# A change to a kernel

A Trainium2 kernel in Tile for eight cores. Each change is traced through the code before it is run; then its result is given, and at the end why.

## The reference

~~~python
import numpy as np
import jax
import jax.numpy as jnp
def _softmax(x, axis=-1):
    return jax.nn.softmax(x, axis=axis)
def _gelu(x):
    return jax.nn.gelu(x, approximate=True)
def _silu(x):
    return jax.nn.silu(x)
def _sigmoid(x):
    return jax.nn.sigmoid(x)
def _layernorm(x, axis=-1, eps=1e-05):
    m = jnp.mean(x, axis=axis, keepdims=True)
    v = jnp.var(x, axis=axis, keepdims=True)
    return (x - m) / jnp.sqrt(v + eps)
def _scatter_add(tgt, idx, src, axis=0):
    return tgt.at[idx].add(src)
def _segment_sum(src, seg, n):
    return jax.ops.segment_sum(src, seg, n)
kernel_name = 'mk_sandwich_d1_jaxref_r4_e4b3e1'
def setup_float32(seed: int=0):
    np.random.seed(seed)
    _w = jnp.asarray
    def _L0_attn_setup():
        import jax, jax.numpy as jnp
        import numpy as np
        LN_EPS = 1e-05
        U_T = 1.0
        key = jax.random.key(0)
        B, L, D, H = (2, 512, 256, 16)
        dk = D // H
        ks = jax.random.split(key, 4)
        x = jax.random.normal(ks[0], (B, L, D), jnp.float32)
        W_qkv = jax.random.normal(ks[1], (3 * D, D), jnp.float32) / np.sqrt(D)
        W_o = jax.random.normal(ks[2], (D, D), jnp.float32) / np.sqrt(D)
        W_LTM = jax.random.normal(ks[3], (H, dk, dk), jnp.float32) * 0.5
        return {'x': x, 'W_qkv': W_qkv, 'W_o': W_o, 'W_LTM': W_LTM, 'V_gs': jnp.zeros((H,), jnp.float32), 'V_T0': jnp.zeros((H,), jnp.float32), 'beta_tau': jnp.ones((H,), jnp.float32), 'beta_gm': jnp.ones((H,), jnp.float32) * 0.1, 'C_ch': jnp.ones((H,), jnp.float32), 'gamma': jnp.ones((H,), jnp.float32) * 0.1, 'alpha_ppd': jnp.ones((1,), jnp.float32), 'IC_threshold': jnp.ones((1,), jnp.float32)}
    _L0_attn_in = _L0_attn_setup()
    def _L0_ffn_setup():
        import jax, jax.numpy as jnp
        import numpy as np
        import math
        BETA = 0.9
        THRESHOLD = 1.0
        NUM_STEPS = 5
        ALPHA = 2.0
        @jax.custom_vjp
        def spike_fn(u):
            return (u > 0).astype(u.dtype)
        def _spike_fwd(u):
            return (spike_fn(u), u)
        def _spike_bwd(u, g):
            s = jnp.pi / 2.0 * ALPHA * u
            return (g * (ALPHA / 2.0) / (1.0 + s * s),)
        spike_fn.defvjp(_spike_fwd, _spike_bwd)
        key = jax.random.key(0)
        k1, k2, k3 = jax.random.split(key, 3)
        n_embd = 256
        x = jax.random.normal(k1, (4, 512, n_embd), dtype=jnp.float32)
        W_fc = jax.random.normal(k2, (4 * n_embd, n_embd), dtype=jnp.float32) / math.sqrt(n_embd)
        W_proj = jax.random.normal(k3, (n_embd, 4 * n_embd), dtype=jnp.float32) / math.sqrt(4 * n_embd)
        return {'x': x, 'W_fc': W_fc, 'W_proj': W_proj}
    _L0_ffn_in = _L0_ffn_setup()
    _d = {'L0_attn_x': _L0_attn_in['x'], 'L0_attn_W_qkv': _L0_attn_in['W_qkv'], 'L0_attn_W_o': _L0_attn_in['W_o'], 'L0_attn_W_LTM': _L0_attn_in['W_LTM'], 'L0_attn_V_gs': _L0_attn_in['V_gs'], 'L0_attn_V_T0': _L0_attn_in['V_T0'], 'L0_attn_beta_tau': _L0_attn_in['beta_tau'], 'L0_attn_beta_gm': _L0_attn_in['beta_gm'], 'L0_attn_C_ch': _L0_attn_in['C_ch'], 'L0_attn_gamma': _L0_attn_in['gamma'], 'L0_attn_alpha_ppd': _L0_attn_in['alpha_ppd'], 'L0_attn_IC_threshold': _L0_attn_in['IC_threshold'], 'L0_ffn_W_fc': _L0_ffn_in['W_fc'], 'L0_ffn_W_proj': _L0_ffn_in['W_proj']}
    _x0 = _d['L0_attn_x']
    _d['L0_attn_x'] = jax.random.normal(jax.random.fold_in(jax.random.key(0), 1), (8, 512, 256), dtype=_x0.dtype)
    del _x0
    return _d
def reference_float32(L0_attn_x, L0_attn_W_qkv, L0_attn_W_o, L0_attn_W_LTM, L0_attn_V_gs, L0_attn_V_T0, L0_attn_beta_tau, L0_attn_beta_gm, L0_attn_C_ch, L0_attn_gamma, L0_attn_alpha_ppd, L0_attn_IC_threshold, L0_ffn_W_fc, L0_ffn_W_proj):
    def _L0_attn_ref(x, W_qkv, W_o, W_LTM, V_gs, V_T0, beta_tau, beta_gm, C_ch, gamma, alpha_ppd, IC_threshold):
        import jax, jax.numpy as jnp
        import numpy as np
        LN_EPS = 1e-05
        U_T = 1.0
        B, L, D = x.shape
        H, dk, _ = W_LTM.shape
        qkv = (x @ W_qkv.T).reshape(B, L, 3, H, dk)
        q, k, v = (qkv[:, :, 0], qkv[:, :, 1], qkv[:, :, 2])
        mu = k.mean(-1, keepdims=True)
        var = ((k - mu) ** 2).mean(-1, keepdims=True)
        k = (k - mu) / jnp.sqrt(var + LN_EPS)
        V_norm = (V_gs[:, None, None] - V_T0[:, None, None] + W_LTM) / U_T
        sp = jax.nn.softplus(V_norm)
        g_ch = beta_tau[:, None, None] * sp
        retention = jnp.exp(-g_ch / C_ch[:, None, None])
        G = beta_gm[:, None, None] * sp * jax.nn.sigmoid(V_norm)
        sign_mask = jnp.tanh(alpha_ppd * (g_ch - IC_threshold))
        coef = gamma[:, None, None] * sign_mask * G
        qL = jnp.moveaxis(q, 1, 0)
        kL = jnp.moveaxis(k, 1, 0)
        vL = jnp.moveaxis(v, 1, 0)
        def step(F, qkv_t):
            q_t, k_t, v_t = qkv_t
            hebbian = jnp.einsum('bhd,bhe->bhde', v_t, k_t)
            F = retention * F + coef * hebbian
            y_t = jnp.einsum('bhde,bhe->bhd', W_LTM + F, q_t)
            return (F, y_t)
        F0 = jnp.zeros((B, H, dk, dk), x.dtype)
        _, yL = jax.lax.scan(step, F0, (qL, kL, vL))
        y = jnp.moveaxis(yL, 0, 1).reshape(B, L, D)
        return y @ W_o.T
    def _L0_ffn_ref(x, W_fc, W_proj):
        import jax, jax.numpy as jnp
        import numpy as np
        import math
        BETA = 0.9
        THRESHOLD = 1.0
        NUM_STEPS = 5
        ALPHA = 2.0
        @jax.custom_vjp
        def spike_fn(u):
            return (u > 0).astype(u.dtype)
        def _spike_fwd(u):
            return (spike_fn(u), u)
        def _spike_bwd(u, g):
            s = jnp.pi / 2.0 * ALPHA * u
            return (g * (ALPHA / 2.0) / (1.0 + s * s),)
        spike_fn.defvjp(_spike_fwd, _spike_bwd)
        h = jnp.square(jax.nn.relu(jnp.einsum('bsd,fd->bsf', x, W_fc)))
        y = jnp.einsum('bsf,df->bsd', h, W_proj)
        def step(mem, _):
            reset = jax.lax.stop_gradient(spike_fn(mem - THRESHOLD))
            mem_new = BETA * mem + y - reset * THRESHOLD
            spk = spike_fn(mem_new - THRESHOLD)
            return (mem_new, spk)
        mem0 = jnp.zeros_like(y)
        _, spks = jax.lax.scan(step, mem0, None, length=NUM_STEPS)
        return jnp.sum(spks, axis=0) / NUM_STEPS
    x = L0_attn_x
    x = x + _layernorm(_L0_attn_ref(_layernorm(x, axis=-1), L0_attn_W_qkv, L0_attn_W_o, L0_attn_W_LTM, L0_attn_V_gs, L0_attn_V_T0, L0_attn_beta_tau, L0_attn_beta_gm, L0_attn_C_ch, L0_attn_gamma, L0_attn_alpha_ppd, L0_attn_IC_threshold), axis=-1)
    x = x + _layernorm(_L0_ffn_ref(_layernorm(x, axis=-1), L0_ffn_W_fc, L0_ffn_W_proj), axis=-1)
    return x
_drawn_inputs = setup_float32
def setup_float32(seed=0):
    import zlib
    import numpy as np
    out = dict(_drawn_inputs(seed))
    spreads = {'L0_attn_V_gs': (0.0, 2.0),
     'L0_attn_V_T0': (0.0, 2.0),
     'L0_attn_beta_tau': (1.0, 0.6),
     'L0_attn_beta_gm': (0.10000000149011612, 0.6),
     'L0_attn_C_ch': (1.0, 0.6),
     'L0_attn_gamma': (0.10000000149011612, 0.6)}
    factors = {}
    for name, (base, spread) in spreads.items():
        noise = np.random.default_rng([zlib.crc32(name.encode()), seed]).standard_normal(out[name].shape)
        drawn = base * np.exp(spread * noise) if base else spread * noise
        out[name] = jnp.asarray(drawn.astype(out[name].dtype))
    for name, factor in factors.items():
        out[name] = (out[name] * factor).astype(out[name].dtype)
    return out
def setup_inputs():
    return {k: jnp.asarray(v).astype(jnp.bfloat16) for k, v in setup_float32(0).items()}
def reference(**inputs):
    out = reference_float32(**{k: v.astype(jnp.float32) for k, v in inputs.items()})
    return jax.tree.map(lambda v: v.astype(jnp.bfloat16), out)
~~~

## The kernel

This version passes the check below.

~~~python
import ml_dtypes
import numpy as np
from concourse import mybir
from concourse.replica_groups import CoreAddress, get_dma_mask_from_physical, logical_to_physical_core_id
F32, F16, BF16 = mybir.dt.float32, mybir.dt.float16, mybir.dt.bfloat16
ALU = mybir.AluOpType
ACT = mybir.ActivationFunctionType
EPS = 1e-5
SCALE = 256.0
def input_shard_spec():
    eight = ("core_a", "core_b", "hbm")
    return {"L0_attn_x": (eight, None, None), "L0_ffn_W_fc": (eight, None), "L0_ffn_W_proj": (None, eight)}
def _spike_thresholds(beta=0.9, threshold=1.0, steps=5):
    f = np.float32
    def count(y):
        mem, n = f(0), 0
        for _ in range(steps):
            reset = f(1.0) if mem - f(threshold) > 0 else f(0.0)
            mem = f(f(f(beta) * mem) + y) - f(reset * f(threshold))
            n += int(mem - f(threshold) > 0)
        return n
    res = []
    for k in range(1, steps + 1):
        lo, hi = f(0), f(4)
        while True:
            mid = f((np.float64(lo) + np.float64(hi)) / 2)
            if mid <= lo or mid >= hi:
                break
            if count(mid) >= k:
                hi = mid
            else:
                lo = mid
        res.append(float(lo))
    return res
def _constants():
    p = np.arange(128)
    eye = np.eye(128)
    blk = (p[:, None] // 16 == p[None, :] // 16).astype(np.float64)
    perm = np.zeros((128, 128))
    perm[p, (p % 16) * 8 + p // 16] = 1
    ind = (p[:, None] % 16 == np.arange(16)[None, :]).astype(np.float64)
    mh = (p[:, None] // 16 == np.arange(8)[None, :]).astype(np.float64)
    sel = np.zeros((128, 4, 128))
    for g in range(2):
        sel[g * 8 + p % 8, g, p] = 1
        sel[g * 8 + p // 16, 2 + g, p] = 1
    cb = np.concatenate([eye, eye - blk / 16, blk / 16, perm, ind, mh], 1)
    dl, h = np.meshgrid(np.arange(4), np.arange(8), indexing="ij")
    me = ((p[:, None, None] // 8 % 4 == dl) & (p[:, None, None] % 8 == h)).reshape(128, 32)
    ch = np.concatenate([eye, np.repeat(me, 16, axis=1), mh], 1)
    cen = (np.eye(256) - 1 / 256).reshape(2, 128, 256).transpose(1, 0, 2).reshape(128, 512)
    return (cb.astype(ml_dtypes.bfloat16), sel[:16].reshape(16, 512).astype(ml_dtypes.bfloat16),
            ch.astype(np.float16), cen.astype(ml_dtypes.bfloat16))
ORDER = """
Qp0 kx0 XEa0 XEb1 rp4 E00 rpE rc5p q0 E01 rc7p k0 C00 Vp1 rc1p XEb0 Kp1 C01 rc3p XEa1 E20 rc0p U00v ks1 E10 K03p U01v
C20 P00 rc2p K02v K01p P01 C10 U20v E11 rc6p S0 P20 v1 U10p E21 C11 pb prb G0 kv1 C21 E41 kl1 U11v rc4p E40 kx1 P10
U21p thA C40 P11 k1 Qp1 S1 thE Y0 C41 P21 U40v q1 U41p E31 S2 wop E30 C31 tf G1 P40 C30 E50 U31p P41 G2 C50 E51 C51
E61 U30v U50p cfA C61 P30 E70 wf P31 U51v XR E60 S3 U61p wo C60 S4 R0 XB R1 U60v FB G3 P60 woc P50 C70 Z03 P51 G4 K00p
R3 z03 r03 U70p Z02 S5 A03 E71 z02 Z00 C71 P61 r02 K10v R2 S6 z00 U71p A02 Z01 z01 r00 P70 r01 A00 G5 A01 Z10 y0 K12p
P71 z10 Y1 G6 K11p R4 K13p r10 Z11 R6 S7 z11 A10 Z13 R5 r11 z13 G7 A11 Z12 z12 r13 R7 r12 A13 A12 y1
"""
def kernel(tc, ins, outs):
    nc = tc.nc
    x_in, out = ins["L0_attn_x"], outs[0]
    theta = _spike_thresholds()
    cb_np, sel_np, ch_np, cen_np = _constants()
    cb_d = nc.inline_tensor(cb_np, name="const_bf")
    sel_d = nc.inline_tensor(sel_np, name="const_sel")
    ch_d = nc.inline_tensor(ch_np, name="const_fp")
    cen_d = nc.inline_tensor(cen_np, name="const_cen")
    v, s, pe, gp = nc.vector, nc.scalar, nc.tensor, nc.gpsimd
    E = mybir.EngineType
    with (
        tc.sbuf_pool(name="res", bufs=1) as res,
        tc.sbuf_pool(name="wk", bufs=3) as wk,
        tc.sbuf_pool(name="w2", bufs=2) as w2,
        tc.sbuf_pool(name="w4", bufs=4) as w4,
    ):
      with (
        tc.psum_pool(name="pev", bufs=2) as pev,
        tc.psum_pool(name="pp", bufs=2) as pp,
        tc.psum_pool(name="ps", bufs=1) as ps,
        tc.psum_pool(name="py", bufs=1) as py,
      ):
        s.preload_act_table_set("natural_log_exp_and_others")
        def T(shape, dt, name):
            return res.tile(shape, dt, name=name)
        def bank(name="sm", dt=F32, shape=None):
            pool = {"sm": ps, "P": pp, "y": py, "ev": pev}[name]
            return pool.tile([128] + list(shape or [512]), dt, name=name)
        def ev():
            return pev.tile([128, 2, 512], F32, name="ev")
        zz = T([128, 512], F16, "zz")
        v.memset(zz[:], 0.0)
        xb = T([128, 4, 256], BF16, "xb")
        xv = x_in[:, :, :].rearrange("o (c j) d -> c (o j) d", j=4)
        wqkv = T([128, 6, 256], BF16, "wqkv")
        wqv = ins["L0_attn_W_qkv"][:, :].rearrange("(b p) d -> p b d", p=128)
        cb = T([128, cb_np.shape[1]], BF16, "cb")
        selt = T([16, 512], BF16, "selt")
        ch = T([128, ch_np.shape[1]], F16, "ch")
        cen = T([128, 2, 256], BF16, "cen")
        wn = T([128, 2, 16], BF16, "wn")
        pr = [T([16, 4], BF16, f"pr{i}") for i in range(2)]
        wo = T([128, 2, 256], BF16, "wo")
        wfl = T([128, 4, 128], BF16, "wfl")
        def param(eng, i):
            n = ["V_gs", "V_T0", "beta_tau", "C_ch", "beta_gm", "gamma", "alpha_ppd", "IC_threshold"][i]
            src = ins["L0_attn_" + n][:].rearrange("(h o) -> h o", o=1)
            eng.dma_start(out=pr[i // 4][:, i % 4 : i % 4 + 1], in_=src if i < 6 else src.broadcast_to([16, 1]))
        nc.sync.dma_start(out=xb[:, 0:2], in_=xv[:, 0:2])
        s.dma_start(out=xb[:, 2:4], in_=xv[:, 2:4])
        gp.dma_start(out=wn[:], in_=ins["L0_attn_W_LTM"][:, :, :].rearrange("(g h) d e -> (h d) g e", g=2))
        nc.sync.dma_start(out=wqkv[:, 2:6], in_=wqv[:, 2:6])
        param(gp, 2)
        param(s, 0)
        nc.sync.dma_start(out=cb[:], in_=cb_d[:, :])
        param(gp, 3)
        param(s, 1)
        nc.sync.dma_start(out=selt[:], in_=sel_d[:, :])
        nc.sync.dma_start(out=ch[:], in_=ch_d[:, :])
        param(gp, 4)
        param(gp, 5)
        nc.sync.dma_start(out=wqkv[:, 0:2], in_=wqv[:, 0:2])
        param(nc.sync, 6)
        param(nc.sync, 7)
        nc.sync.dma_start(out=wfl[:, 0:2], in_=ins["L0_ffn_W_fc"][:, :].rearrange("p (b d) -> p b d", b=2))
        nc.sync.dma_start(out=wfl[:, 2:4], in_=ins["L0_ffn_W_proj"][:, :].rearrange("(b p) d -> p b d", p=128))
        nc.sync.dma_start(out=wo[:], in_=ins["L0_attn_W_o"][:, :].rearrange("(b p) d -> p b d", p=128))
        nc.sync.dma_start(out=cen[:], in_=cen_d[:, :].rearrange("p (k d) -> p k d", k=2))
        identb, mcen, j16, permc, ind, mhb = (
            cb[:, 0:128], cb[:, 128:256], cb[:, 256:384], cb[:, 384:512], cb[:, 512:528], cb[:, 528:536])
        sel = selt[:].rearrange("p (q m) -> p q m", q=4)
        identh, mexp, mhh = ch[:, 0:128], ch[:, 128:640], ch[:, 640:648]
        XR = T([128, 4, 2, 4, 4, 4, 8], F16, "XR")
        rd = T([128, 4, 2, 16], F16, "rd")
        rp = T([128, 5, 2, 16], F32, "rp")
        rc4 = [T([128, 4, 128], F32, f"rc4_{u}") for u in range(8)]
        every = [T([128, 7, 256], BF16, f"every{j}") for j in range(4)]
        mine = [T([128, 256], BF16, f"mine{j}") for j in range(4)]
        wfp = T([128, 4, 128], F16, "wfp")
        wfT8 = T([128, 8, 512], F16, "wfT8")
        cc_ctx = tc.collective(replica_groups=[list(range(8))], shared_outs=[e[:] for e in every] + [wfT8[:]], sems=5)
        cc = cc_ctx.__enter__()
        order = tc.manual_schedule(engines={E.PE, E.DVE, E.Activation, E.Pool})
        order.__enter__()
        gp.memset(rd[:, 3], 1.0)
        gp.memset(rp[:, 0], 1.0)
        for t in rc4:
            gp.memset(t[:, :, 0:1], 0.0)
        mh = T([128, 8], F32, "mh")
        gp.tensor_copy(mh[:], mhb)
        def rstd_of(var, name, n, eps=EPS, scale=1.0):
            t = w2.tile([128, n], F32, name="ln_" + name)
            s.activation(t[:], var, ACT.Ln, bias=eps, scale=scale)
            r = w2.tile([128, n], F32, name="rs_" + name)
            s.activation(r[:], t[:], ACT.Exp, scale=-0.5)
            return r
        def warm(n):
            w = ev()
            for _ in range(n):
                pe.matmul(w[:, 0], zz[:, 0:128], zz[:], start=True, stop=True)
        warm(9)
        st1 = T([128, 4, 6], F32, "st1")
        mv1 = T([128, 4, 2], F32, "mv1")
        rs1 = [None, None]
        for h in range(2):
            for j in (2 * h, 2 * h + 1):
                v.bn_stats(st1[:, j, :], xb[:, j, :])
            for j in (2 * h, 2 * h + 1):
                v.bn_aggr(mv1[:, j, :], st1[:, j, :])
            rs1[h] = rstd_of(mv1[:, 2 * h : 2 * h + 2, 1], "l1", 2)
        wqT = T([128, 2, 256], F16, "wqT")
        wkT = T([128, 2, 256], F16, "wkT")
        wvT = T([128, 2, 2, 16, 8], F16, "wvT")
        tk = bank(shape=[2, 256])
        for kt in range(2):
            for g in range(2):
                pe.matmul(tk[:, kt, g * 128 : (g + 1) * 128], wqkv[:, 2 + g, kt * 128 : (kt + 1) * 128], mcen, start=True, stop=True)
        s.copy(wkT[:], tk[:])
        bd = T([128, 2, 8, 16], BF16, "bd")
        for g in range(2):
            gp.tensor_tensor(
                bd[:, g], mhb.unsqueeze(2).broadcast_to([128, 8, 16]), wn[:, g].unsqueeze(1).broadcast_to([128, 8, 16]), op=ALU.mult)
        gp.memset(XR[:].rearrange("p j g q l m h -> p (j g q l m h)").bitcast(mybir.dt.uint32), 0)
        xn = T([128, 4, 256], F16, "xn")
        xnT = T([128, 2, 4, 128], F16, "xnT")
        tps = []
        for h in range(2):
            tps.append(bank("P", F16, [2, 2, 128]))
            for j in (2 * h, 2 * h + 1):
                v.tensor_scalar(xn[:, j, :], xb[:, j, :], mv1[:, j, 0:1], rs1[h][:, j % 2 : j % 2 + 1], op0=ALU.subtract, op1=ALU.mult)
                for kt in range(2):
                    pe.transpose(tps[h][:, kt, j % 2, :], xn[:, j, kt * 128 : (kt + 1) * 128], identh)
            s.copy(xnT[:, :, 2 * h : 2 * h + 2, :], tps[h][:])
            if h == 0:
                tv = bank("ev", BF16, [4, 128])
                for kt in range(2):
                    for g in range(2):
                        pe.transpose(tv[:, kt * 2 + g, :], wqkv[:, 4 + g, kt * 128 : (kt + 1) * 128], identb)
        s.copy(wvT[:].rearrange("p k g d h -> p (k g) d h"), tv[:].rearrange("p k (h d) -> p k d h", h=8))
        nm1 = T([128, 4], F32, "nm1")
        def per_head(dst, t):
            for i in range(4):
                pe.matmul(dst[:, i // 2, (i % 2) * 8 : (i % 2) * 8 + 4], sel[:, i, :], t[:], start=True, stop=True)
        pv_ps = bank(shape=[6, 16])
        pe.matmul(pv_ps[:, 0:2, :], permc, wn[:], start=True, stop=True)
        for g in range(2):
            pe.matmul(pv_ps[:, 2 + g, :], bd[:, g].rearrange("p h e -> p (h e)"), ind, start=True, stop=True)
        per_head(pv_ps[:, 4:6, :], pr[0])
        pvs = T([128, 6, 16], F32, "pvs")
        v.tensor_copy(pvs[:, 0:4], pv_ps[:, 0:4])
        v.tensor_copy(pvs[:, 4:6].rearrange("p a (b i) -> p a b i", i=8)[:, :, :, 0:4], pv_ps[:, 4:6].rearrange("p a (b i) -> p a b i", i=8)[:, :, :, 0:4])
        pv = pvs[:, 0:4, :]
        prm = pvs[:, 4:6, :].rearrange("p a (b i) -> p (a b) i", i=8)
        def project(lhs, t):
            for kt in range(2):
                pe.matmul(t, lhs(kt), xnT[:, kt].rearrange("p j c -> p (j c)"), start=kt == 0, stop=kt == 1)
        q16 = [T([128, 512], F16, f"q16_{g}") for g in range(2)]
        k16 = [T([128, 512], F16, f"k16_{g}") for g in range(2)]
        v16 = [T([128, 512], F16, f"v16_{g}") for g in range(2)]
        ksq = [T([128, 512], BF16, f"ksq_{g}") for g in range(2)]
        kps = [None, None]
        def b16(ap):
            return ap.broadcast_to([128, 4, 16])
        def b2(i):
            return prm[:, 2:4, i : i + 1].broadcast_to([128, 2, 16])
        def bb(i):
            return prb[:, :, i : i + 1].broadcast_to([128, 2, 16])
        kps[0] = bank("y")
        project(lambda kt: wkT[:, kt, 0:128], kps[0][:])
        s.activation(ksq[0][:], kps[0][:], ACT.Square)
        dv = T([128, 4, 1], F32, "dv")
        v.tensor_tensor(dv[:], prm[:, :, 0:1], prm[:, :, 1:2], op=ALU.subtract)
        V4 = T([128, 4, 16], F32, "V4")
        v.tensor_tensor(V4[:], pv, b16(dv[:]), op=ALU.add)
        ab = T([128, 4, 16], F32, "ab")
        v.scalar_tensor_tensor(ab[:], V4[:], -1.0, V4[:], op0=ALU.mult, op1=ALU.max)
        s.activation(ab[:], ab[:], ACT.Exp, scale=-1.0)
        s.activation(ab[:], ab[:], ACT.Ln, bias=1.0)
        nbt = T([128, 4, 1], F32, "nbt")
        v.reciprocal(nbt[:], prm[:, :, 3:4])
        v.scalar_tensor_tensor(nbt[:], prm[:, :, 2:3], -1.0, nbt[:], op0=ALU.mult, op1=ALU.mult)
        wB = T([128, 2, 16], F16, "wB")
        XW = T([128, 2, 16, 8], F16, "XW")
        gp.tensor_scalar(wB[:], pv[:, 2:4, :], SCALE, None, op0=ALU.mult)
        gp.tensor_tensor(
            XW[:].rearrange("p g d h -> p (g d) h"), wB[:].rearrange("p g d -> p (g d)").unsqueeze(2).broadcast_to([128, 32, 8]),
            mhh.unsqueeze(1).broadcast_to([128, 32, 8]), op=ALU.mult)
        gp.tensor_scalar(nm1[:], mv1[:, :, 0], -1.0, None, op0=ALU.mult)
        vp0 = bank("P")
        project(lambda kt: wvT[:, kt, 0].rearrange("p d h -> p (d h)"), vp0[:])
        tq = bank(dt=BF16, shape=[2, 256])
        for kt in range(2):
            for g in range(2):
                pe.transpose(tq[:, kt, g * 128 : (g + 1) * 128], wqkv[:, g, kt * 128 : (kt + 1) * 128], identb)
        v.tensor_copy(v16[0][:], vp0[:])
        v.tensor_copy(wqT[:], tq[:])
        kl = [None, None]
        def k_var(g, name):
            kv = bank(name)
            pe.matmul(kv[:], j16, ksq[g][:], start=True, stop=True)
            return kv
        def k_ln(g, kv):
            kl[g] = w2.tile([128, 512], F32, name="kl")
            s.activation(kl[g][:], kv[:], ACT.Ln, bias=EPS)
        k_ln(0, k_var(0, "P"))
        sp = T([128, 4, 16], F32, "sp")
        v.scalar_tensor_tensor(sp[:], V4[:], 0.0, ab[:], op0=ALU.max, op1=ALU.add)
        lnr = T([128, 4, 16], F32, "lnr")
        v.tensor_tensor(lnr[:], sp[:], b16(nbt[:]), op=ALU.mult)
        for j in range(3):
            s.activation(rd[:, j], lnr[:, 0:2], ACT.Exp, scale=float(3 - j))
        XE = [[T([128, 4, n, 16], F16, f"XE{g}{i}") for i, n in enumerate((8, 24))] for g in range(2)]
        prb = T([128, 2, 4], F32, "prb")
        sg = T([128, 2, 16], F32, "sg")
        th = T([128, 2, 16], F32, "th")
        gb = T([128, 2, 1], F32, "gb")
        cf = T([128, 2, 16], F32, "cf")
        CR = T([128, 5, 2, 16], F32, "CR")
        XB = T([128, 4, 2, 16, 8], F16, "XB")
        woT = T([128, 2, 256], F16, "woT")
        y16 = [T([128, 512], F16, f"y16_{g}") for g in range(2)]
        bk, ves, Us, Ps, Gs, qks, z16s, r16s, Ss = ({} for _ in range(9))
        def build_xe(g, i):
            n = (8, 24)[i]
            m = slice(0, 8) if i == 0 else slice(8, 32)
            v.tensor_tensor(
                XE[g][i][:],
                mexp.rearrange("p (m e) -> p m e", e=16)[:, m].unsqueeze(1).broadcast_to([128, 4, n, 16]),
                rd[:, :, g].unsqueeze(2).broadcast_to([128, 4, n, 16]),
                op=ALU.mult,
            )
        def copy_bank(dst, key):
            s.copy(dst, bk[key][:])
        def pb():
            bk["pb"] = bank(shape=[2, 16])
            per_head(bk["pb"], pr[1])
        def prb_copy():
            v.tensor_copy(prb[:], bk["pb"][:, 1].rearrange("p (b i) -> p b i", i=8)[:, :, 0:4])
        def th_arg():
            v.tensor_tensor(sg[:], V4[:, 2:4], sp[:, 2:4], op=ALU.subtract)
            v.tensor_tensor(th[:], sp[:, 2:4], b2(2), op=ALU.mult)
            v.tensor_tensor(th[:], th[:], bb(3), op=ALU.subtract)
            v.tensor_tensor(th[:], th[:], bb(2), op=ALU.mult)
            v.tensor_single_scalar(th[:], th[:], 30.0, op=ALU.min)
        def th_exp():
            s.activation(sg[:], sg[:], ACT.Exp)
            s.activation(th[:], th[:], ACT.Exp, scale=2.0)
        def r_power(w):
            s.activation(rp[:, w], lnr[:, 2:4], ACT.Exp, scale=float(w))
        def coef():
            v.scalar_tensor_tensor(gb[:], prb[:, :, 0:1], SCALE, prb[:, :, 1:2], op0=ALU.mult, op1=ALU.mult)
            v.tensor_scalar_add(th[:], th[:], 1.0)
            v.tensor_tensor(cf[:], sp[:, 2:4], sg[:], op=ALU.mult)
            v.reciprocal(th[:], th[:])
            v.tensor_tensor(cf[:], cf[:], gb[:].broadcast_to([128, 2, 16]), op=ALU.mult)
            v.tensor_scalar(th[:], th[:], -2.0, 1.0, op0=ALU.mult, op1=ALU.add)
            v.tensor_tensor(cf[:], cf[:], th[:], op=ALU.mult)
            v.tensor_tensor(CR[:], rp[:], cf[:].unsqueeze(1).broadcast_to([128, 5, 2, 16]), op=ALU.mult)
        def build_xr():
            for h in range(8):
                s.activation(
                    XR[:].rearrange("p j g q l m h -> p (j g q) (l m) h")[:, :, 0:16:5, h],
                    CR[:, 1:5].rearrange("p w g (q l) -> p (w g q) l", l=4), ACT.Copy, scale=mh[:, h : h + 1])
        def build_xb():
            for h in range(8):
                s.activation(
                    XB[:].rearrange("p l g d h -> p (l g d) h")[:, :, h],
                    CR[:, 0:4].rearrange("p l g d -> p (l g d)"), ACT.Copy, scale=mh[:, h : h + 1])
        def build_rc4(u, on_pool):
            g, dl = divmod(u, 4)
            src = rp[:, 4, g].rearrange("p (q l) -> p q l", l=4)[:, :, dl : dl + 1].broadcast_to([128, 4, 127])
            (gp.tensor_copy if on_pool else s.copy)(rc4[u][:, :, 1:128], src)
        def proj(key, name, lhs):
            bk[key] = bank(name)
            project(lhs, bk[key][:])
        def k_square(g):
            s.activation(ksq[g][:], bk["K", g][:], ACT.Square)
        def k_exp(g):
            s.activation(kl[g][:], kl[g][:], ACT.Exp, scale=-0.5)
        def k_norm(g):
            v.tensor_tensor(k16[g][:], bk["K", g][:], kl[g][:], op=ALU.mult)
        def expand(u, i):
            g, dl = divmod(u, 4)
            e = bk["E", u, i] = ev()
            w, m = (XE[g][0], 0) if dl == 0 else (XE[g][1], dl * 8 - 8)
            for j in range(4):
                for q in (2 * i, 2 * i + 1):
                    pe.matmul(
                        e[:, q % 2, j * 128 : (j + 1) * 128],
                        w[q * 32 : (q + 1) * 32, j, m : m + 8].rearrange("p h e -> p (h e)"),
                        v16[g][q * 32 : (q + 1) * 32, j * 128 : (j + 1) * 128],
                        start=True, stop=True)
        def expand_copy(u, i):
            ves[u, i] = wk.tile([128, 2, 512], F16, name="ve", bufs=6)
            s.copy(ves[u, i][:], bk["E", u, i][:])
        def outer(u, i, on_pool):
            Us[u, i] = wk.tile([128, 2, 512], F16, name="U", bufs=7)
            (gp if on_pool else v).tensor_tensor(
                Us[u, i][:], ves[u, i][:], k16[u // 4][:].unsqueeze(1).broadcast_to([128, 2, 512]), op=ALU.mult)
        def state_mm(u, i):
            if u not in Ps:
                Ps[u] = bank("P")
            seg = Ps[u][:, i * 256 : (i + 1) * 256].rearrange("p (q c) -> p q c", q=2)
            pe.matmul(seg[:, :, 0], identh, zz[:, 0:2], start=True, stop=True, skip_group_check=True)
            for j in range(4):
                pe.matmul(
                    seg[:, :, 1:128], identh, Us[u, i][:, :, j * 128 : j * 128 + 127], start=j == 0, stop=j == 3,
                    skip_group_check=True)
        def scan(u):
            Ss[u] = wk.tile([128, 512], F16, name="S")
            v.tensor_tensor_scan(Ss[u][:], rc4[u][:].rearrange("p q c -> p (q c)"), Ps[u][:], 0.0, op0=ALU.mult, op1=ALU.add)
        def query(u):
            Gs[u] = wk.tile([128, 4, 4, 128], F16, name="G", bufs=3)
            v.tensor_tensor(
                Gs[u][:], Ss[u][:].rearrange("p (q c) -> p q c", q=4).unsqueeze(2).broadcast_to([128, 4, 4, 128]),
                q16[u // 4][:].rearrange("p (j c) -> p j c", j=4).unsqueeze(1).broadcast_to([128, 4, 4, 128]), op=ALU.mult)
        def readout(u):
            g, dl = divmod(u, 4)
            for j in range(4):
                for q in range(4):
                    pe.matmul(
                        bk["Y", g][q * 32 : (q + 1) * 32, j * 128 : (j + 1) * 128],
                        XR[:, j, g, q, dl].rearrange("p m h -> p (m h)"),
                        Gs[u][:, q, j, :], start=False, stop=dl == 3, skip_group_check=True)
        def lag_qk(g, l, on_pool):
            n = (4 - l) * 128
            qks[g, l] = wk.tile([128, 512], F16, name="qk")
            (gp if on_pool else v).tensor_tensor(qks[g, l][:, 0:n], q16[g][:, l * 128 : 512], k16[g][:, 0:n], op=ALU.mult)
        def lag_z(g, l):
            n = (4 - l) * 128
            bk["Z", g, l] = bank()
            pe.matmul(bk["Z", g, l][:, 0:n], XB[:, l, g].rearrange("p d h -> p (d h)"), qks[g, l][:, 0:n], start=True, stop=True)
        def lag_copy(g, l):
            n = (4 - l) * 128
            z16s[g, l] = wk.tile([128, 512], F16, name="z16")
            s.copy(z16s[g, l][:, 0:n], bk["Z", g, l][:, 0:n])
        def lag_r(g, l):
            n = (4 - l) * 128
            r16s[g, l] = wk.tile([128, 512], F16, name="r16")
            v.tensor_tensor(r16s[g, l][:, 0:n], z16s[g, l][:, 0:n], v16[g][:, 0:n], op=ALU.mult)
        def lag_acc(g, l):
            pe.matmul(bk["Y", g][:, l * 128 : 512], identh, r16s[g, l][:, 0 : 512 - l * 128], start=False, stop=False, skip_group_check=True)
        def open_y(g):
            bk["Y", g] = bank("y")
            pe.matmul(bk["Y", g][:], XW[:, g].rearrange("p d h -> p (d h)"), q16[g][:], start=True, stop=False, skip_group_check=True)
        def close_y(g):
            for h in range(2):
                sl = slice(h * 256, (h + 1) * 256)
                s.activation(y16[g][:, sl], bk["Y", g][:, sl], ACT.Copy, scale=1.0 / SCALE)
        wop = T([128, 4, 16, 8], BF16, "wop")
        def wo_t():
            to = bk["wo"] = bank(shape=[2, 256])
            for g in range(2):
                for b in range(2):
                    pe.matmul(
                        to[:, g, :], wop[:, b * 2 + g].rearrange("p d h -> p (d h)"), cen[:, b, :],
                        start=b == 0, stop=b == 1)
        def ffn_t():
            bk["tf"] = bank(dt=BF16, shape=[4, 128])
            for b in range(4):
                pe.transpose(bk["tf"][:, b, :], wfl[:, b, :], identb)
        def ffn_bcast():
            inc = cc.remote_dma_broadcast_einops(
                wfT8[:], wfp[:].rearrange("p b f -> p (b f)"), remote_sem=cc.sems[4], repeat="R p f -> S p R f")
            cc.wait_inc(cc.sems[4], inc, acquire=[wfT8[:]])
        bk["K", 0] = kps[0]
        pieces = {
            "pb": pb, "prb": prb_copy, "thA": th_arg, "thE": th_exp, "cfA": coef, "XR": build_xr, "XB": build_xb,
            "rp4": lambda: r_power(4), "rpE": lambda: [r_power(w) for w in (1, 2, 3)],
            "wop": lambda: s.copy(wop[:], wo[:].rearrange("p b (g h d) -> p (b g) d h", g=2, h=8)),
            "wo": wo_t, "woc": lambda: copy_bank(woT[:], "wo"), "tf": ffn_t, "wf": lambda: copy_bank(wfp[:], "tf"), "FB": ffn_bcast,
            "kv1": lambda: bk.__setitem__("kv", k_var(1, "sm")), "kl1": lambda: k_ln(1, bk["kv"]),
            "Kp1": lambda: proj(("K", 1), "y", lambda kt: wkT[:, kt, 128:256]),
            "Vp1": lambda: proj(("V", 1), "sm", lambda kt: wvT[:, kt, 1].rearrange("p d h -> p (d h)")),
            "v1": lambda: copy_bank(v16[1][:], ("V", 1)), "ks1": lambda: k_square(1),
        }
        for g in range(2):
            pieces |= {
                f"Qp{g}": lambda g=g: proj(("Q", g), "sm", lambda kt: wqT[:, kt, g * 128 : (g + 1) * 128]),
                f"q{g}": lambda g=g: copy_bank(q16[g][:], ("Q", g)), f"kx{g}": lambda g=g: k_exp(g), f"k{g}": lambda g=g: k_norm(g),
                f"XEa{g}": lambda g=g: build_xe(g, 0), f"XEb{g}": lambda g=g: build_xe(g, 1),
                f"Y{g}": lambda g=g: open_y(g), f"y{g}": lambda g=g: close_y(g)}
            for l in range(4):
                pieces |= {
                    f"K{g}{l}{e}": lambda g=g, l=l, e=e: lag_qk(g, l, e == "p") for e in "pv"} | {
                    f"{n}{g}{l}": lambda f=f, g=g, l=l: f(g, l)
                    for n, f in (("Z", lag_z), ("z", lag_copy), ("r", lag_r), ("A", lag_acc))}
        for u in range(8):
            pieces |= {f"{n}{u}": lambda f=f, u=u: f(u) for n, f in (("S", scan), ("G", query), ("R", readout))}
            pieces |= {f"rc{u}{e}": lambda u=u, e=e: build_rc4(u, e == "p") for e in "pa"}
            for i in range(2):
                pieces |= {f"{n}{u}{i}": lambda f=f, u=u, i=i: f(u, i) for n, f in (("E", expand), ("C", expand_copy), ("P", state_mm))}
                pieces |= {f"U{u}{i}{e}": lambda u=u, i=i, e=e: outer(u, i, e == "p") for e in "pv"}
        for name in ORDER.split():
            pieces[name]()
        order.__exit__(None, None, None)
      with (
        tc.psum_pool(name="pa", bufs=4) as pa,
        tc.psum_pool(name="ph", bufs=2) as ph,
        tc.psum_pool(name="pb", bufs=2) as pb,
      ):
        order = tc.manual_schedule(engines={E.PE})
        order.__enter__()
        w8 = wfT8[:].rearrange("p r (b f) -> p r b f", b=4)
        st = [{} for _ in range(4)]
        def sumsq(src, name, bias=None):
            a = w4.tile([128, 1], F32, name="ss" + name)
            junk = w4.tile([128, 256], F16, name="junk")
            s.activation(junk[:], src, ACT.Square, bias=0.0 if bias is None else bias, accum_out=a[:])
            return a
        def t0(j):
            op = st[j]["op"] = pa.tile([128, 256], F32, name="pa")[:]
            for g in range(2):
                pe.matmul(op, y16[g][:, j * 128 : (j + 1) * 128], woT[:, g, :], start=g == 0, stop=g == 1)
            st[j]["rs"] = rstd_of(sumsq(op, "a")[:], f"a{j}", 1, scale=1 / 256)
        def t1(j):
            x2 = st[j]["x2"] = w4.tile([128, 256], F32, name="x2")
            v.scalar_tensor_tensor(x2[:], st[j]["op"], st[j]["rs"][:], xb[:, j, :], op0=ALU.mult, op1=ALU.add)
            st[j]["rsb"] = rstd_of(sumsq(x2[:], "b", nm1[:, j : j + 1])[:], f"b{j}", 1, scale=1 / 256)
        def t2(j):
            xf = w4.tile([128, 256], F16, name="xf")
            tp = pb.tile([128, 2, 128], F16, name="pb")
            v.tensor_scalar(xf[:], st[j]["x2"][:], mv1[:, j, 0:1], st[j]["rsb"][:], op0=ALU.subtract, op1=ALU.mult)
            for kt in range(2):
                pe.transpose(tp[:, kt, :], xf[:, kt * 128 : (kt + 1) * 128], identh)
            xfT = st[j]["xfT"] = w4.tile([128, 2, 128], F16, name="xfT")
            v.tensor_copy(xfT[:], tp[:])
        def t3(j):
            h16 = st[j]["h16"] = w4.tile([128, 8, 128], F16, name="h16")
            hr = w2.tile([128, 8, 128], F16, name="hr")
            for half in range(2):
                hp = ph.tile([128, 4, 128], F32, name="ph")
                sl = slice(4 * half, 4 * half + 4)
                for f in range(4):
                    for kt in range(2):
                        pe.matmul(hp[:, f, :], w8[:, 4 * half + f, kt, :], st[j]["xfT"][:, kt, :], start=kt == 0, stop=kt == 1)
                s.activation(hr[:, sl], hp[:], ACT.Relu)
                (v if half else gp).tensor_tensor(h16[:, sl], hr[:, sl], hr[:, sl], op=ALU.mult)
        def t4(j):
            yp = pb.tile([128, 2, 128], F32, name="pb")
            for dk in range(2):
                for n, f in enumerate((4, 5, 6, 7, 0, 1, 2, 3)):
                    pe.matmul(yp[:, dk, :], w8[:, f, 2 + dk, :], st[j]["h16"][:, f, :], start=n == 0, stop=n == 7)
            yf = st[j]["yf"] = w4.tile([128, 256], F16, name="yf")
            s.copy(yf[:], yp[:].rearrange("p k c -> p (k c)"))
        def t5(j):
            cnt = st[j]["cnt"] = pa.tile([128, 256], F32, name="pa")[:]
            cmp = w2.tile([128, 5, 256], BF16, name="cmp")
            acc = w4.tile([128, 2, 256], BF16, name="acc")
            def spike(k):
                v.tensor_single_scalar(cmp[:, k], st[j]["yf"][:], theta[k], op=ALU.is_gt)
            spike(0)
            spike(1)
            gp.tensor_tensor(acc[:, 0], cmp[:, 0], cmp[:, 1], op=ALU.add)
            spike(2)
            spike(3)
            spike(4)
            v.tensor_tensor(acc[:, 1], cmp[:, 2], cmp[:, 3], op=ALU.add)
            v.tensor_tensor(acc[:, 1], acc[:, 1], cmp[:, 4], op=ALU.add)
            for n in (1, 0):
                for dk in range(2):
                    pe.matmul(cnt, acc[:, n, dk * 128 : (dk + 1) * 128], cen[:, dk, :], start=n == 1 and dk == 0, stop=n == 0 and dk == 1)
        def t6(j):
            rsc = rstd_of(sumsq(st[j]["cnt"], "c")[:], f"c{j}", 1, eps=25.0 * EPS, scale=1 / 256)
            v.scalar_tensor_tensor(mine[j][:], st[j]["cnt"], rsc[:], st[j]["x2"][:], op0=ALU.mult, op1=ALU.add)
        ov = out[:, :, :].rearrange("r (c j) d -> c j r d", j=4)
        def send(j):
            for arm in tc.SwitchCoreId([E.Pool, E.SP], n=128):
                rank = arm.logical % 8
                chip = [logical_to_physical_core_id(arm.logical - rank + r, arm // 128) for r in range(8)]
                masks = [get_dma_mask_from_physical(p, chip[0]) for p in chip]
                root = CoreAddress.from_physical(chip[0])
                if rank:
                    cc.remote_dma(
                        every[j][:, rank - 1, :], mine[j][:], remote_sem=cc.sems[j],
                        pid=root.pnc, routing_id=root.rid, dma_engine_mask=masks[rank])
                else:
                    cc.wait_inc(cc.sems[j], sum(m.bit_count() for m in masks[1:]), acquire=[every[j][:]])
                    nc.sync.dma_start(out=ov[:, j, 0], in_=mine[j][:])
                    nc.sync.dma_start(out=ov[:, j, 1:8], in_=every[j][:])
        for j in range(4):
            t0(j)
        w = ph.tile([128, 512], F32, name="ph")
        for _ in range(10):
            pe.matmul(w[:], zz[:, 0:128], zz[:], start=True, stop=True)
        for f, j in (
            (t1, 0), (t1, 1), (t2, 0), (t1, 2), (t2, 1), (t1, 3), (t3, 0), (t2, 2), (t3, 1), (t2, 3), (t4, 0), (t3, 2), (t4, 1),
            (t5, 0), (t3, 3), (t6, 0), (t4, 2), (t5, 1), (t6, 1), (t4, 3), (t5, 2), (t6, 2), (t5, 3), (t6, 3)):
            f(j)
            if f is t6:
                send(j)
        order.__exit__(None, None, None)
        cc_ctx.__exit__(None, None, None)
~~~

## The check

Each version is built for the chip and then run in the instruction-level simulator with its race detector on. The run must end, and the outputs must be finite and agree with the reference within bounds. A version can fail by a data race, a semaphore race, a deadlock, NaN or inf, wrong values, a read of memory that it has not written, or a refusal by the build. The simulator fills memory that was never written with NaN and refuses most reads of bytes that still belong to an earlier tile. Tile gives a tile its slot at its first write; tiles of one tag take their slots in the order in which the code first writes them, while other ready work may be reordered; a deadlock over slots is found when the kernel is built. The race detector takes semaphore waits and drains, with what follows from them, as order. Queue order serves between TensorE's matmuls and transposes, except in the row-tile case below; on another engine it does not order a compute instruction's write after an earlier compute instruction's read, whatever the distance. It also counts as data races, when nothing orders them, two engines on one PSUM bank and 32-partition quadrant, reads included; two matmuls from different row tiles of one tiling mode into one bank and quadrant; and two Pool instructions in which different Q7 cores both read or both write the same 16 partitions, the cores being counted from each operand's start partition. A wait on an engine's compute instruction covers its earlier compute instructions. Most reads of SBUF or PSUM bytes last written under another tensor's name are refused, padding included.

## Change 1, to the kernel above

~~~diff
--- before.py
+++ after.py
@@ -58,6 +58,12 @@
 E61 U30v U50p cfA C61 P30 E70 wf P31 U51v XR E60 S3 U61p wo C60 S4 R0 XB R1 U60v FB G3 P60 woc P50 C70 Z03 P51 G4 K00p
 R3 z03 r03 U70p Z02 S5 A03 E71 z02 Z00 C71 P61 r02 K10v R2 S6 z00 U71p A02 Z01 z01 r00 P70 r01 A00 G5 A01 Z10 y0 K12p
 P71 z10 Y1 G6 K11p R4 K13p r10 Z11 R6 S7 z11 A10 Z13 R5 r11 z13 G7 A11 Z12 z12 r13 R7 r12 A13 A12 y1
+"""
+ORDER2 = """
+T0 pre T1 s0 c0 warm l0 c1 s1 T2 m0 l1 c2 s2 n0 x1 l2 d0 m2 X1 m1 n2 x0 n1 d2 t0 X0 d1 T3 x2 f0a t1 s3 c3 F00 X2 f1a
+F01 l3 r00 m3 F10 x3 r01 F11 h00w X3 r10 h01w t2 Y00 r11 f2v Y01 h10w n3 h11w F21 y0 d3 Y11 a0 r21 b0 t3 p0 F20 f3a
+Y10 r20 h21w F30 y1 h20w C0 r30 a1 Y20 b1 p1 q0 F31 e0 Y21 M0 r31 h30w C1 N0 y2 h31w Y30 q1 a2 e1 Y31 b2 p2 y3 M1 C2
+a3 N1 b3 q2 p3 e2 M2 C3 N2 q3 e3 M3 N3
 """
 def kernel(tc, ins, outs):
     nc = tc.nc
@@ -457,74 +463,113 @@
             pieces[name]()
         order.__exit__(None, None, None)
       with (
-        tc.psum_pool(name="pa", bufs=4) as pa,
-        tc.psum_pool(name="ph", bufs=2) as ph,
+        tc.psum_pool(name="pa", bufs=3) as pa,
+        tc.psum_pool(name="ph", bufs=3) as ph,
         tc.psum_pool(name="pb", bufs=2) as pb,
       ):
-        order = tc.manual_schedule(engines={E.PE})
+        order = tc.manual_schedule(engines={E.PE, E.DVE, E.Activation, E.Pool})
         order.__enter__()
         w8 = wfT8[:].rearrange("p r (b f) -> p r b f", b=4)
-        st = [{} for _ in range(4)]
-        def sumsq(src, name, bias=None):
-            a = w4.tile([128, 1], F32, name="ss" + name)
-            junk = w4.tile([128, 256], F16, name="junk")
-            s.activation(junk[:], src, ACT.Square, bias=0.0 if bias is None else bias, accum_out=a[:])
-            return a
-        def t0(j):
-            op = st[j]["op"] = pa.tile([128, 256], F32, name="pa")[:]
+        ops, xcs, x2s, tps, xfTs, hps, hrs, h16s, yps, yfs, cmps, accs, cnts = ({} for _ in range(13))
+        def t4(shape, dt, name):
+            return w4.tile([128] + shape, dt, name=name)
+        def sumsq(src, dst):
+            junk = w2.tile([128, 256], F16, name="junk")
+            s.activation(junk[:], src, ACT.Square, accum_out=dst)
+        def rstd(dst, src, eps=EPS):
+            s.activation(dst, src, ACT.Ln, bias=eps, scale=1.0 / 256)
+            s.activation(dst, dst, ACT.Exp, scale=-0.5)
+        sc = {(n, j): T([128, 1], F32, f"{n}{j}") for n in ("soo", "sox", "sxx", "rs", "rsb", "sc", "rsc") for j in range(4)}
+        xbc = [T([128, 256], BF16, f"xbc{j}") for j in range(4)]
+        def centre():
+            for j in range(4):
+                gp.tensor_scalar(sc["sxx", j][:], mv1[:, j, 1:2], 256.0, None, op0=ALU.mult)
+                gp.tensor_scalar(xbc[j][:], xb[:, j, :], mv1[:, j, 0:1], None, op0=ALU.subtract)
+        def warm2():
+            w = ph.tile([128, 512], F32, name="ph")
+            for _ in range(2):
+                pe.matmul(w[:], zz[:, 0:128], zz[:], start=True, stop=True)
+        def out_proj(j):
+            ops[j] = pa.tile([128, 256], F32, name="pa")
             for g in range(2):
-                pe.matmul(op, y16[g][:, j * 128 : (j + 1) * 128], woT[:, g, :], start=g == 0, stop=g == 1)
-            st[j]["rs"] = rstd_of(sumsq(op, "a")[:], f"a{j}", 1, scale=1 / 256)
-        def t1(j):
-            x2 = st[j]["x2"] = w4.tile([128, 256], F32, name="x2")
-            v.scalar_tensor_tensor(x2[:], st[j]["op"], st[j]["rs"][:], xb[:, j, :], op0=ALU.mult, op1=ALU.add)
-            st[j]["rsb"] = rstd_of(sumsq(x2[:], "b", nm1[:, j : j + 1])[:], f"b{j}", 1, scale=1 / 256)
-        def t2(j):
-            xf = w4.tile([128, 256], F16, name="xf")
-            tp = pb.tile([128, 2, 128], F16, name="pb")
-            v.tensor_scalar(xf[:], st[j]["x2"][:], mv1[:, j, 0:1], st[j]["rsb"][:], op0=ALU.subtract, op1=ALU.mult)
+                pe.matmul(ops[j][:], y16[g][:, j * 128 : (j + 1) * 128], woT[:, g, :], start=g == 0, stop=g == 1)
+        def cross(j):
+            junk = w2.tile([128, 256], F16, name="junkv")
+            v.scalar_tensor_tensor(junk[:], ops[j][:], 2.0, xbc[j][:], op0=ALU.mult, op1=ALU.mult, accum_out=sc["sox", j][:])
+        def var2(j):
+            rs = sc["rs", j]
+            t = t4([1], F32, "t")
+            v.scalar_tensor_tensor(t[:], sc["soo", j][:], rs[:], sc["sox", j][:], op0=ALU.mult, op1=ALU.add)
+            v.scalar_tensor_tensor(sc["rsb", j][:], t[:], rs[:], sc["sxx", j][:], op0=ALU.mult, op1=ALU.add)
+        def resid(j):
+            xcs[j] = t4([256], F16, "xc")
+            v.scalar_tensor_tensor(xcs[j][:], ops[j][:], sc["rs", j][:], xbc[j][:], op0=ALU.mult, op1=ALU.add)
+        def resid2(j):
+            x2s[j] = t4([256], F32, "x2")
+            gp.tensor_scalar(x2s[j][:], xcs[j][:], mv1[:, j, 0:1], None, op0=ALU.add)
+        diags = {}
+        def diag(j):
+            diags[j] = t4([128], F16, "diag")
+            v.tensor_scalar(diags[j][:], identh, sc["rsb", j][:], None, op0=ALU.mult)
+        def transp(j):
+            tps[j] = pb.tile([128, 2, 128], F32, name="pb")
             for kt in range(2):
-                pe.transpose(tp[:, kt, :], xf[:, kt * 128 : (kt + 1) * 128], identh)
-            xfT = st[j]["xfT"] = w4.tile([128, 2, 128], F16, name="xfT")
-            v.tensor_copy(xfT[:], tp[:])
-        def t3(j):
-            h16 = st[j]["h16"] = w4.tile([128, 8, 128], F16, name="h16")
-            hr = w2.tile([128, 8, 128], F16, name="hr")
-            for half in range(2):
-                hp = ph.tile([128, 4, 128], F32, name="ph")
-                sl = slice(4 * half, 4 * half + 4)
+                pe.matmul(tps[j][:, kt, :], xcs[j][:, kt * 128 : (kt + 1) * 128], diags[j][:], start=True, stop=True)
+        def xft(j, on_act):
+            xfTs[j] = t4([2, 128], F16, "xfT")
+            (s.copy if on_act else v.tensor_copy)(xfTs[j][:], tps[j][:])
+        def ffn1(j, h):
+            hp = hps[j, h] = ph.tile([128, 4, 128], F32, name="ph")
+            for f in range(4):
+                for kt in range(2):
+                    pe.matmul(hp[:, f, :], w8[:, 4 * h + f, kt, :], xfTs[j][:, kt, :], start=kt == 0, stop=kt == 1)
+        def relu(j, h):
+            hrs[j, h] = w4.tile([128, 4, 128], F16, name="hr")
+            s.activation(hrs[j, h][:], hps[j, h][:], ACT.Relu)
+        def square(j, h, how):
+            h16s[j, h] = w4.tile([128, 4, 128], F16, name="h16", bufs=8)
+            if how == "v":
+                r = w4.tile([128, 4, 128], F16, name="hr")
+                v.tensor_single_scalar(r[:], hps[j, h][:], 0.0, op=ALU.max)
+                v.tensor_tensor(h16s[j, h][:], r[:], r[:], op=ALU.mult)
+            else:
+                (gp if how == "p" else v).tensor_tensor(h16s[j, h][:], hrs[j, h][:], hrs[j, h][:], op=ALU.mult)
+        def ffn2(j, h):
+            first = j not in yps
+            if first:
+                yps[j] = pb.tile([128, 2, 128], F32, name="pb")
+            for dk in range(2):
                 for f in range(4):
-                    for kt in range(2):
-                        pe.matmul(hp[:, f, :], w8[:, 4 * half + f, kt, :], st[j]["xfT"][:, kt, :], start=kt == 0, stop=kt == 1)
-                s.activation(hr[:, sl], hp[:], ACT.Relu)
-                (v if half else gp).tensor_tensor(h16[:, sl], hr[:, sl], hr[:, sl], op=ALU.mult)
-        def t4(j):
-            yp = pb.tile([128, 2, 128], F32, name="pb")
-            for dk in range(2):
-                for n, f in enumerate((4, 5, 6, 7, 0, 1, 2, 3)):
-                    pe.matmul(yp[:, dk, :], w8[:, f, 2 + dk, :], st[j]["h16"][:, f, :], start=n == 0, stop=n == 7)
-            yf = st[j]["yf"] = w4.tile([128, 256], F16, name="yf")
-            s.copy(yf[:], yp[:].rearrange("p k c -> p (k c)"))
-        def t5(j):
-            cnt = st[j]["cnt"] = pa.tile([128, 256], F32, name="pa")[:]
-            cmp = w2.tile([128, 5, 256], BF16, name="cmp")
-            acc = w4.tile([128, 2, 256], BF16, name="acc")
-            def spike(k):
-                v.tensor_single_scalar(cmp[:, k], st[j]["yf"][:], theta[k], op=ALU.is_gt)
-            spike(0)
-            spike(1)
-            gp.tensor_tensor(acc[:, 0], cmp[:, 0], cmp[:, 1], op=ALU.add)
-            spike(2)
-            spike(3)
-            spike(4)
-            v.tensor_tensor(acc[:, 1], cmp[:, 2], cmp[:, 3], op=ALU.add)
-            v.tensor_tensor(acc[:, 1], acc[:, 1], cmp[:, 4], op=ALU.add)
+                    pe.matmul(
+                        yps[j][:, dk, :], w8[:, 4 * h + f, 2 + dk, :], h16s[j, h][:, f, :], start=first and f == 0,
+                        stop=not first and f == 3, skip_group_check=True)
+        def yf(j):
+            yfs[j] = t4([256], F16, "yf")
+            s.copy(yfs[j][:], yps[j][:].rearrange("p k c -> p (k c)"))
+        def spike(j, k):
+            cmps[j, k] = w2.tile([128, 256], BF16, name=f"cmp{k}")
+            v.tensor_single_scalar(cmps[j, k][:], yfs[j][:], theta[k], op=ALU.is_gt)
+        def spikes_a(j):
+            spike(j, 0)
+            spike(j, 1)
+        def sum_a(j):
+            accs[j, 0] = t4([256], BF16, "acca")
+            gp.tensor_tensor(accs[j, 0][:], cmps[j, 0][:], cmps[j, 1][:], op=ALU.add)
+        def spikes_b(j):
+            for k in (2, 3, 4):
+                spike(j, k)
+            a = accs[j, 1] = t4([256], BF16, "accb")
+            v.tensor_tensor(a[:], cmps[j, 2][:], cmps[j, 3][:], op=ALU.add)
+            v.tensor_tensor(a[:], a[:], cmps[j, 4][:], op=ALU.add)
+        def count(j):
+            cnts[j] = pa.tile([128, 256], F32, name="pa")
             for n in (1, 0):
                 for dk in range(2):
-                    pe.matmul(cnt, acc[:, n, dk * 128 : (dk + 1) * 128], cen[:, dk, :], start=n == 1 and dk == 0, stop=n == 0 and dk == 1)
-        def t6(j):
-            rsc = rstd_of(sumsq(st[j]["cnt"], "c")[:], f"c{j}", 1, eps=25.0 * EPS, scale=1 / 256)
-            v.scalar_tensor_tensor(mine[j][:], st[j]["cnt"], rsc[:], st[j]["x2"][:], op0=ALU.mult, op1=ALU.add)
+                    pe.matmul(
+                        cnts[j][:], accs[j, n][:, dk * 128 : (dk + 1) * 128], cen[:, dk, :], start=n == 1 and dk == 0,
+                        stop=n == 0 and dk == 1)
+        def final(j):
+            v.scalar_tensor_tensor(mine[j][:], cnts[j][:], sc["rsc", j][:], x2s[j][:], op0=ALU.mult, op1=ALU.add)
         ov = out[:, :, :].rearrange("r (c j) d -> c j r d", j=4)
         def send(j):
             for arm in tc.SwitchCoreId([E.Pool, E.SP], n=128):
@@ -540,16 +585,23 @@
                     cc.wait_inc(cc.sems[j], sum(m.bit_count() for m in masks[1:]), acquire=[every[j][:]])
                     nc.sync.dma_start(out=ov[:, j, 0], in_=mine[j][:])
                     nc.sync.dma_start(out=ov[:, j, 1:8], in_=every[j][:])
+        pieces = {"pre": centre, "warm": warm2}
         for j in range(4):
-            t0(j)
-        w = ph.tile([128, 512], F32, name="ph")
-        for _ in range(10):
-            pe.matmul(w[:], zz[:, 0:128], zz[:], start=True, stop=True)
-        for f, j in (
-            (t1, 0), (t1, 1), (t2, 0), (t1, 2), (t2, 1), (t1, 3), (t3, 0), (t2, 2), (t3, 1), (t2, 3), (t4, 0), (t3, 2), (t4, 1),
-            (t5, 0), (t3, 3), (t6, 0), (t4, 2), (t5, 1), (t6, 1), (t4, 3), (t5, 2), (t6, 2), (t5, 3), (t6, 3)):
-            f(j)
-            if f is t6:
-                send(j)
+            pieces |= {
+                f"{n}{j}": lambda f=f, j=j: f(j)
+                for n, f in (
+                    ("T", out_proj), ("c", cross), ("m", var2), ("x", resid), ("X", resid2), ("d", diag), ("t", transp), ("y", yf),
+                    ("a", spikes_a), ("p", sum_a), ("b", spikes_b), ("C", count), ("M", final), ("N", send))}
+            pieces |= {
+                f"s{j}": lambda j=j: sumsq(ops[j][:], sc["soo", j][:]), f"l{j}": lambda j=j: rstd(sc["rs", j][:], sc["soo", j][:]),
+                f"n{j}": lambda j=j: rstd(sc["rsb", j][:], sc["rsb", j][:]),
+                f"q{j}": lambda j=j: sumsq(cnts[j][:], sc["sc", j][:]),
+                f"e{j}": lambda j=j: rstd(sc["rsc", j][:], sc["sc", j][:], 25.0 * EPS),
+                f"f{j}a": lambda j=j: xft(j, True), f"f{j}v": lambda j=j: xft(j, False)}
+            for h in range(2):
+                pieces |= {f"{n}{j}{h}": lambda f=f, j=j, h=h: f(j, h) for n, f in (("F", ffn1), ("r", relu), ("Y", ffn2))}
+                pieces |= {f"h{j}{h}{e}": lambda j=j, h=h, e=e: square(j, h, e) for e in "vwp"}
+        for name in ORDER2.split():
+            pieces[name]()
         order.__exit__(None, None, None)
         cc_ctx.__exit__(None, None, None)
~~~

### Trace

1. Hunks in order.
 - ORDER2: a new schedule string.
 - PSUM pools: `pa` 4→3 and `ph` 2→3, `pb` stays 2, so 8 banks in all. `manual_schedule` now fixes PE, DVE, Activation and Pool.
 - `t0`..`t6` are replaced by small pieces. New `res` tiles are `sc` (28 of [128,1] F32) and `xbc` (4 of [128,256] BF16).
 - `centre`, `cross`, `var2`: the variance of the layernorm ahead of the FFN comes from soo, sox and sxx.
 - `resid` makes a centred F16 `xc`, and `resid2` adds the mean back on Pool.
 - `diag`, `transp`: matmul against a scaled identity replaces the transpose, with an F32 tile under tag `pb`.
 - `ffn1`, `relu`, `square`, `ffn2`: split by half h, and `ffn2` carries one accumulation over two calls.
 - Spikes and counts are split, and `cmp0`..`cmp4` are separate tags in `w2`.
 - The driver becomes a dictionary of pieces run in ORDER2.

2. Tag `pa`, three slots: T0, T1, T2, T3, C0..C3. Does T3 stall for ever? `ops[1]` is last read by `x1` and `ops[0]` by `x0`. Both stand before `T3` on DVE, and neither needs anything from T3. C0..C2 come after `x2` and `x3`. C3 needs the slot of `cnts[0]`, freed by `q0` and `M0`, both earlier in the string. No cycle.

3. Tag `ph`, three slots: warm, F00, F01, F10, F11, F21, F20, F30, F31. F10 can take the warm tile, which only PE touches. F11 needs `r00`, which precedes it. F21 needs `r01`, F20 needs `r10`, F30 needs `r11`, and F31 needs `r21`; each is listed earlier. This closes.

4. Tag `pb`, two slots: t0, t1, t2, Y00, Y11, t3, Y20, Y30 as first writes. t2 follows `f0a`; Y00 follows `f1a`. Y11 creates `yps[1]`, since `first = j not in yps`, and needs `f2v`, which is earlier. t3 needs `y0`, earlier. Y20 needs `y1` or `f3a`, and Y30 the other; both precede. The order holds.

5. SBUF tags. `hr` has four slots and `r00 r01 r10` precede `h00w h01w`, so r11 is only the fourth. `h16` has eight tiles for eight slots. Each `cmp` tag has two slots: the a2 write needs `p0` (Pool), listed earlier, and b2 needs b0's own sums on DVE. Total growth is small, because `ss`, `acc`, `xf` and the old five-plane `cmp` are gone. No space sum is needed.

6. Operands.
 - `cross` takes `ops[j]` from PSUM and `xbc` from SBUF, one PSUM input, with its accumulator output in F32.
 - Pool's `centre`, `resid2` and `sum_a` touch SBUF only: `mv1`, `xb`, `xcs`, `cmps`.
 - `transp` multiplies F16 by F16 into F32 PSUM.
 All of these are legal.

7. First writers. `sc["sxx"]` and `xbc` are written by `pre` before `c0`, `m0` and `x1` read them. `soo` comes from `s{j}` before `l{j}`, and `sox` from `c{j}` before `m{j}`. For j=2 the order is c2, s2, l2, m2, n2, d2, x2, t2. For j=3 it is s3, c3, l3, m3, x3, n3, d3, t3. Every read has a writer under the same name; `n{j}` rewrites `rsb` in place by Ln then Exp on one engine, with Tile's semaphores.

8. Algebra. With xc = rs·op + xbc, the sum of squares is rs²·soo + rs·2Σ(op·xbc) + Σxbc². `var2` computes (soo·rs + sox)·rs + sxx, where sox carries the 2.0 and sxx = 256·var. That matches. `wo` is centred by `cen`, so op has zero mean over the row. `transp` gives xcᵀ·diag(rsb), which is the normalised transpose. Each start there is followed by no resumption of the other half, so `tps` is safe.

9. Now `ffn2`. The flag is `start=first and f == 0` inside `for dk in range(2)`. `yps[j]` is [128, 2, 128] F32, which is 1024 bytes per partition. Both dk halves therefore lie in one 2 KiB bank, over all four quadrants. Question: does the dk=1 start disturb dk=0?
 - Y00 (first True), dk=0: f=0 starts, clears the bank's bits, writes columns 0–127 and sets their bits. f=1,2,3 add. Columns 0–127 now hold the sum over chunks 0–3.
 - Y00, dk=1: f=0 starts again. By the Trainium skill's PSUM page, a first matmul with that flag clears the written bits of the whole 2 KiB bank on the quadrants it writes, not the data. The bits of columns 0–127 go clear while their data stays. Columns 128–255 are written and f=1,2,3 add.
 - Y01 (first False), dk=0, f=0: start is False and the bits of columns 0–127 are clear, so the matmul overwrites. The sum over chunks 0–3 is lost. f=1,2,3 add, leaving chunks 4–7 only.
 - Y01, dk=1: bits are set, so it adds correctly to all eight chunks.

10. Does some other line save it? `skip_group_check=True` silences a check on groups and changes no bits. No memset or earlier matmul intervenes: between Y00 and Y01 PE runs nothing into that bank. Y11 then Y10 for j=1 behaves alike, keeping only chunks 0–3 for dk=0. j=2 (Y20, Y21) and j=3 (Y30, Y31) repeat the first case. The removed `t4` ran all eight chunks of one dk before the next dk's start, so no group was resumed after a clear.

11. Effect. `yf` columns 0–127 hold about half of the projection's terms, so thresholds `theta[k]` are met for different elements. The counts in half of the 256 features change, and the layernorm rescales the row by a changed variance. The values stay finite: `ln` sees a non-negative sum plus 25·EPS. Errors are of the order of the normalised term itself, on every row of every core.

12. Remaining places. `send` is unchanged, but Pool's order now holds it between `sum_a` pieces. A root core's wait for others depends on their `M`, which needs nothing from the root's later work, so no cycle appears. `manual_schedule` over a core switch on Pool is builder behaviour that the printed lines do not settle. Two engines on one PSUM bank, such as `c{j}` and `s{j}` both reading `ops[j]`, lie in one tile, where Tile serialises them.

13. Weighing. Slots, writers and operands close. The lost half-sum of step 9 is certain on every schedule, since PE's order is fixed. It raises no error and gives finite numbers. The forecast is that the run ends and the comparison with the reference fails.

Verdict before the run: it gives wrong values (chance of passing: 4 in 100).

### Result

The version gave wrong values.

~~~text
AssertionError: relative error 3.621821e-01 > 2e-2
assert 0.3621820888138482 < 0.02
~~~

## Trying a fix

Step 9 found this fault. The error 3.62e-01 against 2e-2 fits its lost half-sum in `ffn2`, where `start=first and f == 0` fires again at dk=1. The repair tried here leaves one start per `yps[j]` bank, the first matmul issued. Other split groups are never resumed after a clear.

~~~diff
--- before.py
+++ after.py
@@ -542,5 +542,5 @@
                 for f in range(4):
                     pe.matmul(
-                        yps[j][:, dk, :], w8[:, 4 * h + f, 2 + dk, :], h16s[j, h][:, f, :], start=first and f == 0,
+                        yps[j][:, dk, :], w8[:, 4 * h + f, 2 + dk, :], h16s[j, h][:, f, :], start=first and dk == 0 and f == 0,
                         stop=not first and f == 3, skip_group_check=True)
         def yf(j):
~~~

The dk=0 start clears the bank's bits once. The first dk=1 matmul then finds the bits of columns 128–255 clear and overwrites; every later matmul adds in both halves. Slots, order and reads stay as they were. The remaining risk is precision: the BF16 rounding of `xbc` shifts a few elements across `theta`, estimated at roughly 1e-2 of error, below the bound but not far below it. Chance of passing: 88 in 100.

The patched version passed the check.

The pass confirms that the single start cures the fault: the resumed first half now adds to its partial sum, with no added order and the whole change kept. It leaves the error estimate of roughly 1e-2 unproven, since a pass shows only that the bound holds, and the patched version was not run on a chip. The printed code shows no other place to mend.

## Why change 1 failed

The deciding rule is from the Trainium skill's page "PSUM — Partial Sum Buffer": a starting matmul clears the written bits of its whole bank in the quadrants it writes, not the data. The former `t4` also started once per dk in one bank, but ran all eight chunks of a dk before the next start. A chip would give wrong numbers too, by the same measured rule, with no error raised; not run.

The trace in hindsight. The forecast was right. Steps 9 and 10 decided it, and both hold. Step 5 is false in "`r00 r01 r10` precede `h00w h01w`": ORDER2 reads `r01 F11 h00w X3 r10 h01w`, so `h00w` stands before `r10`. Its conclusion stands, since `r11` is still the fourth `hr` tile for four slots. Step 12 left the schedule over the core switch open; the patched version passed with that schedule unchanged.

To carry over. When another group starts in the same PSUM bank and quadrant before an accumulation is complete, follow the written bits: that start clears the bits of the open group, and its next matmul without a start overwrites the partial sum.
